# A change to a kernel

A Trainium2 kernel in raw Bass. Each change is traced through the code before it is run; then its result is given, and at the end why.

## The inputs

The reference program's inputs, by name, type and shape:

~~~text
x: float32 [64, 32, 256]
ctx_1024: float32 [64, 257, 256]
L0_xattn_Wk: float32 [256, 256]
L0_xattn_Wv: float32 [256, 256]
L0_xattn_bv: float32 [256]
L0_xattn_Wq: float32 [256, 256]
L0_xattn_bq: float32 [256]
L0_xattn_Wo: float32 [256, 256]
L0_xattn_bo: float32 [256]
L0_attn_w_qkv: float32 [256, 3072]
L0_attn_w_gate: float32 [256, 1024]
L0_attn_w_out: float32 [1024, 256]
L0_ffn_gate_w: float32 [8, 256]
L0_ffn_w1: float32 [8, 1024, 256]
L0_ffn_w2: float32 [8, 256, 1024]
L0_ffn_w3: float32 [8, 1024, 256]
~~~

## The kernel

This version passes the check below. Parts that the changes do not touch are left out, as marked.

~~~python
from contextlib import ExitStack
import numpy as np
import concourse.bass as bass
from concourse import mybir
F32 = mybir.dt.float32
F32R = mybir.dt.float32r
I32 = mybir.dt.int32
U32 = mybir.dt.uint32
ALU = mybir.AluOpType
ACT = mybir.ActivationFunctionType
AX = mybir.AxisListType
P = 128
B, T, D = 64, 32, 256
S = 257
DC = D // P
BT = P // T
NT = B // BT
KC = S // P
H, HD = 16, 64
HF = H * HD
FC = HF // P
E, HID = 8, 1024
HC = HID // P
TOP = 2
SLOT_TILES = (TOP * NT * P + E * (P - 1)) // P
SLOTS = SLOT_TILES * P
MAXT = NT
LN_EPS = 1e-5
DEN_EPS = 1e-6
C_ID = 0
C_MASK = C_ID + P
C_TWOS = C_MASK + T
C_LOW = C_TWOS + P
C_ONES = C_LOW + P
C_BATCH = C_ONES + P
C_IOTA = C_BATCH + BT
C_STEP = C_IOTA + E
C_TILE = C_STEP + MAXT
# ... lines 39 to 42 left out
C_END = C_EPS2 + 1
def constants():
# ... lines 45 to 50 left out
    c[:, C_ONES:C_ONES + P] = 1.0
    c[:, C_BATCH:C_BATCH + BT] = p[:, None] // T == np.arange(BT)[None, :]
    c[:, C_IOTA:C_IOTA + E] = np.arange(E)
    c[:, C_STEP:C_STEP + MAXT] = P * np.arange(MAXT)
# ... lines 55 to 60 left out
def wait(eng, sem, value):
    if isinstance(value, int) and value <= 0:
        return
    eng.wait_ge(sem, value)
def skewed(eng, step, first, lo, hi, last):
    for t in range(first, lo):
        step(t, t % 2)
    with eng.Fori(0, (hi - lo) // 2) as i:
        for u in range(2):
            step(lo + 2 * i + u, (lo + u) % 2)
    for t in range(hi, last):
        step(t, t % 2)
def valid(t, n):
    return not isinstance(t, int) or 0 <= t < n
def program(nc, a, out):
    with ExitStack() as ctx:
        build(nc, ctx, a, out)
def build(nc, ctx, a, out):
    BASE = 16512
    TOP_ADDR = 229344
    EXP_BYTES = 2 * DC * HID * 4
    W13_AT = TOP_ADDR - E * EXP_BYTES
    EARLY = 2
    LATE_AT = W13_AT + EARLY * EXP_BYTES
    slab = ctx.enter_context(nc.sbuf_tensor("slab", [P, (TOP_ADDR - BASE) // 4], F32))
    at = {"low": BASE, "late": LATE_AT}
    def place(name, shape, dtype=F32, where="low"):
        n = 4
        for d in shape[1:]:
            n *= d
        t = nc.alloc_sbuf_tensor_at(name, shape, dtype, offset=at[where])
        at[where] += (n + 31) // 32 * 32
        return t
# ... lines 94 to 105 left out
    gw = place("gw", [P, DC, E])
    w_out_hi = nc.alloc_sbuf_tensor_at("w_out_hi", [P, FC, D], F32R, offset=at["low"])
    w_out = place("w_out", [P, FC, D])
    shared = at["low"]
    w13 = nc.alloc_sbuf_tensor_at("w13", [P, E, 2, DC, HID], F32, offset=W13_AT)
# ... lines 111 to 114 left out
    SW = 512
    NPIECE = DC * 4 * HF // SW
# ... lines 117 to 121 left out
    stage = place("stage", [P, 2, SW], where="late")
    ctx_n = place("ctx_n", [P, 2, BT, KC, D], where="late")
    ctx_t = place("ctx_t", [P, 2, BT, DC, S])
    ctx_l = place("ctx_l", [BT, 2, D])
    bqc = place("bqc", [P, DC])
    bvc = place("bvc", [P, DC])
# ... lines 128 to 140 left out
    prob = place("prob", [P, 2, S + 3])
    p_last = place("p_last", [P, 2, BT])
    pT = place("pT", [P, 2, KC, P])
    pTl = place("pTl", [BT, 2, P])
    cn = place("cn", [P, D])
    cT = place("cT", [P, DC, P])
    zero = place("zero", [P, D])
    assert at["low"] <= W13_AT and at["late"] <= TOP_ADDR - 2 * DC * 4 * HF * 4, (at, W13_AT)
    at["low"], at["late"] = shared, LATE_AT
    att = place("att", [P, 2, FC, 2, T], where="late")
    den = place("den", [P, 2, FC * 2 * T], where="late")
    neg = place("neg", [P, 2, 512], where="late")
    ex = place("ex", [P, 2, 512], where="late")
    w_out_lo = place("w_out_lo", [P, FC, D], F32R, "late")
    goh = place("goh", [P, FC, 2 * P], F32R, "late")
    assert at["late"] <= TOP_ADDR - 2 * DC * 4 * HF * 4
    qT = place("qT", [P, FC, 2 * P])
    kT = place("kT", [P, FC, 2 * P])
    xT_hi = place("xT_hi", [P, DC, 2 * P], F32R)
    xT_lo = place("xT_lo", [P, DC, 2 * P], F32R)
    v_sb = place("v_sb", [P, 2, HF])
    gol = nc.alloc_sbuf_tensor_at("gol", [P, 2, FC, 2 * P], F32R, offset=at["low"])
    goT = place("goT", [P, 2, FC, 2 * P])
    xn2 = place("xn2", [P, 2, D])
    assert at["low"] <= W13_AT, (at, W13_AT)
    PC = 1024
# ... lines 167 to 171 left out
    IN_SLOTS = 4
# ... lines 173 to 178 left out
    both = place("both", [P, NT, E])
# ... lines 180 to 212 left out
    ps = ctx.enter_context(nc.psum_tensor("ps", [P, 8, 512], F32))
    xn_d = nc.dram_tensor("xn_d", ((NT + 1) * P, D), F32, kind="Internal").ap()
    def sem(name):
        return ctx.enter_context(nc.semaphore(name))
    l_con, l_wx, l_wo, l_z = (sem(n) for n in ("l_con", "l_wx", "l_wo", "l_z"))
    XQ = 4
# ... lines 219 to 225 left out
    (x_ln, x_tr, x_xnT, x_qk, x_qkT, x_sc, x_max, x_nmax, x_exp, x_plast, x_pt, x_pT, x_pv, x_norm, x_ct, x_cT,
     x_out, x_bias, x_x1, x_bn) = (sem("x_" + n) for n in (
         "ln", "tr", "xnT", "qk", "qkT", "sc", "max", "nmax", "exp", "plast", "pt", "pT", "pv", "norm", "ct", "cT",
         "out", "bias", "x1", "bn"))
    (a_ln, a_tr, a_hi, a_lo, a_qk, a_neg, a_e, a_qku, a_gt, a_gtu, a_v, a_vu, a_sc, a_att, a_den, a_de, a_rec, a_norm,
     a_num, a_o, a_y, a_x2, a_bn) = (sem("a_" + n) for n in (
         "ln", "tr", "hi", "lo", "qk", "neg", "e", "qk_used", "gate", "gate_used", "v", "v_used", "sc", "att", "den",
         "de", "rec", "norm", "num", "o", "y", "x2", "bn"))
    a_gh, a_gl, a_wh, a_wl, a_wr = (sem("a_" + n) for n in ("gate_hi", "gate_lo", "w_out_hi", "w_out_lo", "w_out_round"))
    g_ln, g_tr, g_xT, g_mm, g_sc, g_max, g_idx, r_step, r_d, r_e1, r_sum, r_in, r_tab, r_map, r_done = (
        sem(n) for n in ("g_ln", "g_tr", "g_xT", "g_mm", "g_sc", "g_max", "g_idx", "r_step", "r_d", "r_e1",
# ... lines 237 to 245 left out
    X_LO, X_HI = 4, 12
    @block.sync
    def _(sp):
# ... lines 249 to 256 left out
        def load(t, p):
            if not valid(t, NT):
                return
            wait(sp, x_sc, t - 1)
            sp.dma_start(ctx_t[:, p, :, :, :].rearrange("p b c s -> p (b c s)"), a["ctxT"][t, :, :]).then_inc(l_ctxT[p], 16)
            wait(sp, x_pv, t - 1)
            sp.dma_start(ctx_n[:, p, :, :, :].rearrange("p b c d -> p (b c d)"), a["ctxN"][t, :, :]).then_inc(l_ctxN[p], 16)
            sp.dma_start(ctx_l[:, p, :], a["ctxL"][t, :, :]).then_inc(l_ctxN[p], 16)
            wait(sp, s_split_lo, t - 1)
            sp.dma_start(stage[:, p, :], a["w_a"][:, bass.ds(t * SW, SW)]).then_inc(l_stage[p], 16)
        for t in range(2):
            load(t, t)
        sp.dma_start(w_out[:, :, :], a["w_out"].rearrange("(c p) n -> p c n", p=P)).then_inc(l_wo, 16)
        sp.dma_start(gw[:, :, :], a["gate"].rearrange("(c p) n -> p c n", p=P)).then_inc(l_wo, 16)
        for t in range(2, X_LO):
            load(t, t % 2)
        with sp.Fori(0, (X_HI - X_LO) // 2) as i:
            for u in range(2):
                load(X_LO + 2 * i + u, u)
        for t in range(X_HI, NT):
            load(t, t % 2)
        def load_expert(e):
            sp.dma_start(w13[:, e, :, :, :].rearrange("p w c h -> p (w c h)"), a["w13"][e, :, :]).then_inc(l_w13, 16)
        for e in range(EARLY):
            load_expert(e)
        sp.wait_ge(a_v, 4 * NT // 2)
        for e in range(E // 2, E):
            load_expert(e)
        sp.wait_ge(a_num, NT // 2)
        sp.wait_ge(a_y, NT // 2)
        for e in range(EARLY + 1, E // 2):
            load_expert(e)
        sp.wait_ge(a_x2, NT // 2)
        sp.dma_start(out[0:NT * P, :].rearrange("(t p) d -> p t d", p=P), x_all[:, :, :]).then_inc(o_init, 16)
        for q in range(XQ):
            sp.wait_ge(g_ln, (q + 1) * NT // XQ)
            ts = slice(q * NT // XQ, (q + 1) * NT // XQ)
            sp.dma_start(xn_d[ts.start * P:ts.stop * P, :].rearrange("(t p) d -> p t d", p=P), xn3[:, ts, :]).then_inc(g_keep, 16)
        sp.wait_ge(g_keep, 16 * XQ)
        sp.wait_ge(g_tr, NT)
        load_expert(EARLY)
        def load_w2(t):
            e = sp.value_load(tile_e[0:1, bass.ds(t, 1)], min_val=0, max_val=E - 1)
            for c in range(2):
                wait(sp, f_dlo, 2 * (t - 1) + c + 1)
                sp.dma_start(w2_sb[:, c * HC // 2:(c + 1) * HC // 2, :].rearrange("p c d -> p (c d)"),
                             a["w2"][bass.ds(e, 1), :, c * HC // 2 * D:(c + 1) * HC // 2 * D].rearrange("e p n -> (e p) n")).then_inc(f_w2[c], 16)
        sp.wait_ge(r_done, 1)
        load_w2(0)
        with sp.Fori(1, SLOT_TILES) as t:
            load_w2(t)
        sp.wait_ge(f_st, 16 * SLOT_TILES)
    @block.gpsimd
    def _(pool):
        pool.memset(zero[:, :], 0.0).then_inc(s_zero, 1)
# ... lines 312 to 317 left out
        with pool.Fori(0, NT // 2) as i:
            for p in range(2):
# ... lines 320 to 326 left out
                pool.tensor_tensor(lo_all[:, bass.ds(t * SW, SW)], stage[:, p, :],
                                   hi_all[:, bass.ds(t * SW, SW)].bitcast(F32), ALU.subtract).then_inc(s_split_lo, 1)
        def gather(t):
            if not valid(t, SLOT_TILES):
                return
            wait(pool, f_xtr, t)
            pool.indirect_dma_start(xs_sb[:, :], None, xn_d, bass.IndirectOffsetOnAxis(slot_row[:, t:t + 1], 0)).then_inc(f_xs, 16)
# ... lines 334 to 337 left out
        def scatter(t):
            if not valid(t, SLOT_TILES):
                return
            pool.wait_ge(f_y, t + 1)
            wait(pool, f_st, 16 * t)
            pool.indirect_dma_start(out, bass.IndirectOffsetOnAxis(slot_row[:, t:t + 1], 0), y_sb[:, :], None,
                                    compute_op=ALU.add).then_inc(f_st, 16)
# ... lines 345 to 350 left out
    def _(pe):
        def mm3(dst, l_hi, l_lo, r_hi, r_lo, first, last):
            pe.matmul(dst, l_hi, r_hi, start=first, stop=False)
            pe.matmul(dst, l_hi, r_lo, start=False, stop=False)
            return pe.matmul(dst, l_lo, r_hi, start=False, stop=last)
# ... lines 356 to 373 left out
        for ec in range(DC):
            pe.matmul(ps[:, 3, 0:D], bvb[:, ec, :], wo[:, ec, :], start=ec == 0, stop=False)
        pe.matmul(ps[:, 3, 0:D], ones[0:1, :], bor[0:1, :], start=False, stop=True).then_inc(s_mm, 1)
        pe.wait_ge(s_ev, 6)
        def tr(t, p):
            if not valid(t, NT):
                return
            wait(pe, x_ln, t + 1)
            wait(pe, x_xnT, t)
            for dc in range(DC):
                m = pe.transpose(ps[:, 2, dc * P:(dc + 1) * P], xn[:, p, dc * P:(dc + 1) * P], ident)
            m.then_inc(x_tr, 1)
        def qk(t, p):
            if not valid(t, NT):
                return
            wait(pe, x_xnT, t + 1)
            wait(pe, x_qkT, t)
            for oc in range(DC):
                for dc in range(DC):
                    m = pe.matmul(ps[:, 3, oc * P:(oc + 1) * P], m_qk[:, dc, oc * P:(oc + 1) * P], xnT[:, p, dc, :],
                                  start=dc == 0, stop=dc == DC - 1)
            m.then_inc(x_qk, 1)
        def scores(t, p):
            if not valid(t, NT):
                return
            pe.wait_ge(l_ctxT[p], 8 * (t - p) + 16)
            wait(pe, x_qkT, t + 1)
            wait(pe, x_exp, t - 1)
            for dc in range(DC):
                for b in range(BT):
                    m = pe.matmul(ps[b * T:(b + 1) * T, p, 0:S], qkT[:, p, dc, b * T:(b + 1) * T], ctx_t[:, p, b, dc, :],
                                  start=dc == 0, stop=dc == DC - 1, tile_position=(0, b * T))
            m.then_inc(x_sc, 1)
        def p_tr(t, p):
            if not valid(t, NT):
                return
            wait(pe, x_plast, t + 1)
            wait(pe, x_pT, t)
            for kc in range(KC):
                pe.transpose(ps[:, 4, kc * P:(kc + 1) * P], prob[:, p, kc * P:(kc + 1) * P], ident)
            pe.transpose(ps[0:BT, 4, KC * P:(KC + 1) * P], p_last[:, p, :], ident).then_inc(x_pt, 1)
        def pv(t, p):
            if not valid(t, NT):
                return
            wait(pe, x_pT, t + 1)
            wait(pe, x_norm, t)
            pe.wait_ge(l_ctxN[p], 16 * (t - p) + 32)
            pe.matmul(ps[:, 5, 0:D], pTl[:, p, :], ctx_l[:, p, :], start=True, stop=False, skip_group_check=True)
            for kc in range(KC):
                for b in range(BT):
                    m = pe.matmul(ps[b * T:(b + 1) * T, 5, 0:D], pT[:, p, kc, b * T:(b + 1) * T], ctx_n[:, p, b, kc, :],
                                  start=False, stop=kc == KC - 1, tile_position=(0, b * T), skip_group_check=True)
            m.then_inc(x_pv, 1)
        def c_tr(t, p):
            if not valid(t, NT):
                return
            wait(pe, x_norm, t + 1)
            wait(pe, x_cT, t)
            for dc in range(DC):
                m = pe.transpose(ps[:, 6, dc * P:(dc + 1) * P], cn[:, dc * P:(dc + 1) * P], ident)
            m.then_inc(x_ct, 1)
        def proj(t, p):
            if not valid(t, NT):
                return
            wait(pe, x_cT, t + 1)
            wait(pe, x_x1, t)
            for dc in range(DC):
                m = pe.matmul(ps[:, 7, 0:D], cT[:, dc, :], w_vo[:, dc, :], start=dc == 0, stop=dc == DC - 1)
            m.then_inc(x_out, 1)
        def xstep(t, p):
            scores(t, p)
            tr(t + 2, p)
            pv(t - 1, 1 - p)
            qk(t + 1, 1 - p)
            p_tr(t, p)
            c_tr(t - 1, 1 - p)
            proj(t - 2, p)
        skewed(pe, xstep, -2, X_LO, X_HI, NT + 2)
        NR = NT // 2
        def a_trs(r):
            if not valid(r, NR):
                return
            wait(pe, a_ln, 2 * r + 2)
            wait(pe, a_o, 4 * r - 4)
            for dc in range(DC):
                for s in range(2):
                    m = pe.transpose(ps[:, 7, dc * 2 * P + s * P:dc * 2 * P + (s + 1) * P],
                                     xn2[:, s, dc * P:(dc + 1) * P], ident)
            m.then_inc(a_tr, 1)
        def across(bank, f):
            for half in range(2):
                cols = slice(f + half * P, f + (half + 1) * P)
                for dc in range(DC):
                    m = mm3(ps[:, bank, half * 2 * P:(half + 1) * 2 * P], wa_hi[:, dc, cols], wa_lo[:, dc, cols],
                            xT_hi[:, dc, :], xT_lo[:, dc, :], dc == 0, dc == DC - 1)
            return m
        def a_qks(r, ns):
            for n in ns:
                if n < 4:
                    wait(pe, a_vu, 4 * (r - 1) + n + 1)
                else:
                    wait(pe, a_qku, 8 * r + n - 3)
                across(n % 4, (n % 2) * HF + (n // 2) * 2 * P).then_inc(a_qk, 1)
        def a_gates(r):
            for n in range(4):
                wait(pe, a_qku, 8 * r + n + 5)
                across(n, 3 * HF + n * 2 * P).then_inc(a_gt, 1)
        def a_values(r):
            for n in range(4):
                s, j = n // 2, n % 2
                wait(pe, a_gtu, 4 * r + n + 1)
                f = 2 * HF + j * 512
                for dc in range(DC):
                    m = mm3(ps[:, n, :], xT_hi[:, dc, s * P:(s + 1) * P], xT_lo[:, dc, s * P:(s + 1) * P],
                            wa_hi[:, dc, f:f + 512], wa_lo[:, dc, f:f + 512], dc == 0, dc == DC - 1)
                m.then_inc(a_v, 1)
        def a_scores(r):
            wait(pe, a_qku, 8 * r + 8)
            wait(pe, a_o, 4 * r)
            for s in range(2):
                for c in range(FC):
                    for b in range(BT):
                        tok = slice(s * P + b * T, s * P + (b + 1) * T)
                        for h in range(2):
                            rows = slice(h * HD, (h + 1) * HD)
                            m = pe.matmul(ps[b * T:(b + 1) * T, 4 + h, (s * FC + c) * T:(s * FC + c + 1) * T],
                                          kT[rows, c, tok], qT[rows, c, tok], start=True, stop=True,
                                          tile_position=(h * HD, b * T))
            m.then_inc(a_sc, 1)
        def a_dens(r):
            wait(pe, a_att, 2 * r + 2)
            for s in range(2):
                pe.matmul(ps[:, 4 + s, :], con[:, C_TWOS:C_TWOS + P], att[:, s, :, :, :].rearrange("p c h t -> p (c h t)"),
                          start=True, stop=True).then_inc(a_den, 1)
        def a_nums(r):
            wait(pe, a_norm, 2 * r + 2)
            wait(pe, a_x2, r)
            wait(pe, a_vu, 4 * r + 4)
            for s in range(2):
                for c in range(FC):
                    for h in range(2):
                        for b in range(BT):
                            rows = slice(b * T, (b + 1) * T)
                            m = pe.matmul(ps[h * HD:(h + 1) * HD, 4 + b, (2 * c + s) * T:(2 * c + s + 1) * T],
                                          v_sb[rows, s, (2 * c + h) * HD:(2 * c + h + 1) * HD], att[rows, s, c, h, :],
                                          start=True, stop=True, tile_position=(b * T, h * HD))
            m.then_inc(a_num, 1)
        def a_proj(r, u):
            wait(pe, a_gl, 4 * r + 4)
            wait(pe, a_wr, 4)
            for s in range(2):
                rows = slice(s * P, (s + 1) * P)
                for c in range(FC):
                    m = mm3(ps[:, 6, s * D:(s + 1) * D], goh[:, c, rows], gol[:, u, c, rows], w_out_hi[:, c, :], w_out_lo[:, c, :],
                            c == 0, c == FC - 1)
            m.then_inc(a_y, 1)
        def astep(r, u):
            now, before = valid(r, NR), valid(r - 1, NR)
            if now:
                wait(pe, a_lo, r + 1)
                a_qks(r, range(0, 2))
            if before:
                a_dens(r - 1)
            if now:
                a_qks(r, range(2, 8))
                a_gates(r)
            if before:
                a_nums(r - 1)
            if now:
                a_values(r)
            a_trs(r + 1)
            if before:
                a_proj(r - 1, 1 - u)
            if now:
                a_scores(r)
        a_trs(0)
        pe.wait_ge(s_split_lo, NPIECE)
        pe.wait_ge(l_wo, 32)
        for r in range(NR + 1):
            astep(r, r % 2)
        def gstep(t, p):
            if valid(t, NT):
                wait(pe, g_ln, t + 1)
                wait(pe, g_xT, t - 1)
                for dc in range(DC):
                    m = pe.transpose(ps[:, p, dc * P:(dc + 1) * P],
                                     xn3[:, t, dc * P:(dc + 1) * P], ident)
                m.then_inc(g_tr, 1)
            if valid(t - 1, NT):
                wait(pe, g_xT, t)
                wait(pe, g_sc, t - 2)
                for dc in range(DC):
                    m = pe.matmul(ps[:, 2 + 1 - p, 0:E], xT3[:, 1 - p, dc, :], gw[:, dc, :], start=dc == 0, stop=dc == DC - 1)
                m.then_inc(g_mm, 1)
        for t in range(NT + 1):
            gstep(t, t % 2)
        pe.wait_ge(r_sum, 1)
        pe.matmul(ps[:, 4, 0:NT * E], con[:, C_LOW:C_LOW + P], both[:, :, :].rearrange("p t e -> p (t e)"), start=True, stop=True)
        pe.matmul(ps[:, 5, 0:NT * E], ones, both[:, :, :].rearrange("p t e -> p (t e)"), start=True, stop=True).then_inc(r_sum, 1)
        for q in range(TOP * NT // 4):
            pe.wait_ge(r_in, q + 1)
# ... lines 575 to 579 left out
        def xtr(t):
            if not valid(t, SLOT_TILES):
                return
            wait(pe, f_xs, 16 * (t + 1))
            wait(pe, f_xl, t)
            for dc in range(DC):
                m = pe.transpose(ps[:, 6, dc * P:(dc + 1) * P], xs_sb[:, dc * P:(dc + 1) * P], ident)
            m.then_inc(f_xtr, 1)
        def up(t):
            if not valid(t, SLOT_TILES):
                return
            wait(pe, f_xl, t + 1)
            for c in range(4):
                wait(pe, f_silu if c % 2 == 0 else f_h, 2 * t - 1 + c // 2)
                wait(pe, f_ulo, 4 * t + c + 1)
                for dc in range(DC):
                    cols = slice(dc * 512, (dc + 1) * 512)
                    m = mm3(ps[:, c, :], xh[:, dc, :], xl[:, dc, :], w_hi[:, c, cols], w_lo[:, c, cols],
                            dc == 0, dc == DC - 1)
                m.then_inc(f_up, 1)
        def down(t):
# ... lines 601 to 604 left out
            for c in range(HC):
                half_ = c // (HC // 2)
                if c % (HC // 2) == 0:
                    wait(pe, f_dlo, 2 * t + half_ + 1)
                cols = slice(c % (HC // 2) * D, (c % (HC // 2) + 1) * D)
                m = mm3(ps[:, 7, 0:D], hh[:, c, :], hl[:, c, :], w_hi[:, 4 + half_, cols], w_lo[:, 4 + half_, cols],
                        c == 0, c == HC - 1)
                if c % (HC // 2) == HC // 2 - 1:
                    m.then_inc(f_dn, 1)
        def htr(t):
            if not valid(t, SLOT_TILES):
                return
            wait(pe, f_h, 2 * t + 2)
            wait(pe, f_hl, t)
            for c in range(HC):
                m = pe.transpose(ps[:, 4 + c // 4, (c % 4) * P:(c % 4 + 1) * P], h_sb[:, c * P:(c + 1) * P], ident)
            m.then_inc(f_t, 1)
        def fstep(t):
            up(t)
            xtr(t + 1)
            down(t - 1)
            htr(t)
# ... lines 627 to 634 left out
    def _(act):
        act.wait_ge(s_mm, 1)
        act.activation(m_qk[:, :, :], ps[:, 0, :].rearrange("p (c d) -> p c d", c=DC), ACT.Copy).then_inc(s_ev, 1)
        act.wait_ge(s_mm, 2)
        act.activation(c_qk[:, :], ps[:, 1, 0:DC], ACT.Copy).then_inc(s_ev, 1)
        act.wait_ge(s_mm, 3)
        act.activation(w_vo[:, :, :], ps[:, 2, :].rearrange("p (c d) -> p c d", c=DC), ACT.Copy).then_inc(s_ev, 1)
        act.wait_ge(s_mm, 4)
        act.activation(bias[:, :], ps[:, 3, 0:D], ACT.Copy).then_inc(s_ev, 3)
        def deviation(n):
            act.wait_ge(s_var, n + 1)
            act.activation(rstd[n][:, :], rstd[n][:, :], ACT.Sqrt, bias=eps[:, 0:1]).then_inc(s_sqrt, 1)
        deviation(0)
        def xT_ev(t, p):
            if not valid(t, NT):
                return
            wait(act, x_tr, t + 1)
            wait(act, x_qk, t - 1)
            act.activation(xnT[:, p, :, :], ps[:, 2, 0:D].rearrange("p (c d) -> p c d", c=DC), ACT.Copy).then_inc(x_xnT, 1)
        def qk_ev(t, p):
            if not valid(t, NT):
                return
            wait(act, x_qk, t + 1)
            wait(act, x_sc, t - 1)
            for dc in range(DC):
                m = act.activation(qkT[:, p, dc, :], ps[:, 3, dc * P:(dc + 1) * P], ACT.Identity, bias=c_qk[:, dc:dc + 1])
            m.then_inc(x_qkT, 1)
        def exp(t, p):
            if not valid(t, NT):
                return
            wait(act, x_nmax, t + 1)
            wait(act, x_pt, t - 1)
            act.activation(prob[:, p, 0:S], ps[:, p, 0:S], ACT.Exp, bias=nmx[:, p, :], scale=D ** -0.5,
                           accum_out=rs[:, p, :]).then_inc(x_exp, 1)
        def pT_ev(t, p):
            if not valid(t, NT):
                return
            wait(act, x_pt, t + 1)
            wait(act, x_pv, t - 1)
            act.activation(pT[:, p, :, :], ps[:, 4, 0:KC * P].rearrange("p (c d) -> p c d", c=KC), ACT.Copy)
            act.activation(pTl[:, p, :], ps[0:BT, 4, KC * P:(KC + 1) * P], ACT.Copy).then_inc(x_pT, 1)
        def cT_ev(t, p):
            if not valid(t, NT):
                return
            wait(act, x_ct, t + 1)
            wait(act, x_out, t)
            act.activation(cT[:, :, :], ps[:, 6, 0:D].rearrange("p (c d) -> p c d", c=DC), ACT.Copy).then_inc(x_cT, 1)
        def xstep(t, p):
            xT_ev(t + 2, p)
            exp(t, p)
            qk_ev(t + 1, 1 - p)
            pT_ev(t, p)
            cT_ev(t - 1, 1 - p)
        skewed(act, xstep, -2, X_LO, X_HI, NT + 1)
        deviation(1)
        NR = NT // 2
        def a_hi_ev(r):
            if not valid(r, NR):
                return
            wait(act, a_tr, r + 1)
            wait(act, a_v, 4 * r)
            act.activation(xT_hi[:, :, :], ps[:, 7, :].rearrange("p (c d) -> p c d", c=DC), ACT.Copy).then_inc(a_hi, 1)
        def elu_parts(r, ns):
            for n in ns:
                wait(act, a_qk, 8 * r + n + 1)
                wait(act, a_e, 8 * r + n - 1)
                act.activation(neg[:, n % 2, :], ps[:, n % 4, :], ACT.Relu, scale=-1.0).then_inc(a_neg, 1)
                wait(act, a_neg, 8 * r + n + 1)
                wait(act, a_qku, 8 * r + n - 1)
                act.activation(ex[:, n % 2, :], neg[:, n % 2, :], ACT.Exp, scale=-1.0).then_inc(a_e, 1)
        def pair(t, n):
            return t[:, 2 * n:2 * n + 2, :].rearrange("p c n -> p (c n)")
        def w_out_round():
            act.wait_ge(l_wo, 32)
            for n in range(4):
                act.activation(pair(goh, n), pair(w_out, n), ACT.Copy).then_inc(a_wh, 1)
            for n in range(4):
                act.wait_ge(a_wl, n + 1)
                act.activation(pair(w_out_hi, n), pair(goh, n).bitcast(F32), ACT.Copy).then_inc(a_wr, 1)
        def gated_hi(r, u):
            wait(act, a_o, 4 * r + 4)
            wait(act, a_y, r)
            for n in range(4):
                act.activation(pair(goh, n), pair(goT[:, u, :, :], n), ACT.Copy).then_inc(a_gh, 1)
        def den_ev(r):
            for s in range(2):
                wait(act, a_den, 2 * r + s + 1)
                act.activation(den[:, s, :], ps[:, 4 + s, :], ACT.Identity, bias=con[:, C_EPS2:C_EPS2 + 1]).then_inc(a_de, 1)
        def astep(r, u):
            now, before = valid(r, NR), valid(r - 1, NR)
            if now:
                elu_parts(r, range(0, 2))
            if before:
                den_ev(r - 1)
            if now:
                elu_parts(r, range(2, 8))
                for n in range(4):
                    wait(act, a_gt, 4 * r + n + 1)
                    wait(act, a_y, r - 1)
                    act.activation(goT[:, u, 2 * n:2 * n + 2, :].rearrange("p c n -> p (c n)"), ps[:, n, :], ACT.Tanh,
                                   scale=0.5).then_inc(a_gtu, 1)
                if before:
                    gated_hi(r - 1, 1 - u)
                for n in range(4):
                    s, j = n // 2, n % 2
                    wait(act, a_v, 4 * r + n + 1)
                    wait(act, a_num, r)
                    act.activation(v_sb[:, s, j * 512:(j + 1) * 512], ps[:, n, :], ACT.Copy).then_inc(a_vu, 1)
            elif before:
                gated_hi(r - 1, 1 - u)
            a_hi_ev(r + 1)
            if r == 0:
                w_out_round()
        a_hi_ev(0)
        for r in range(NR + 1):
            astep(r, r % 2)
        deviation(2)
        def gstep(t, p):
            wait(act, g_tr, t + 1)
            wait(act, g_mm, t - 1)
            act.activation(xT3[:, p, :, :], ps[:, p, 0:D].rearrange("p (c d) -> p c d", c=DC), ACT.Copy).then_inc(g_xT, 1)
        skewed(act, gstep, 0, 4, NT, NT)
        act.wait_ge(r_d, 1)
        act.activation(e1[:, :], dv[:, :], ACT.Exp).then_inc(r_e1, 1)
        def up_hi(t, cs, e):
            if not valid(t, SLOT_TILES):
                return
            for c in cs:
                wait(act, f_up, 4 * (t - 1) + c + 1)
                act.activation(w_hi[:, c, :].rearrange("p (c n) -> p c n", c=DC),
                               w13[:, bass.ds(e, 1), c % 2, :, c // 2 * 512:(c // 2 + 1) * 512].rearrange("p a c n -> p (a c) n"),
                               ACT.Copy).then_inc(f_uhi, 1)
        def down_hi(t):
            if not valid(t, SLOT_TILES):
                return
            for c in range(2):
                wait(act, f_w2[c], 16 * (t + 1))
                wait(act, f_dn, 2 * (t - 1) + c + 1)
                src = w2_sb[:, c * HC // 2:(c + 1) * HC // 2, :].rearrange("p c d -> p (c d)")
                act.activation(w_hi[:, 4 + c, :], src, ACT.Copy).then_inc(f_dhi, 1)
        def silu(t, j):
            if not valid(t, SLOT_TILES):
                return
            wait(act, f_up, 4 * t + 2 * j + 1)
            wait(act, f_t, t)
            act.activation(h_sb[:, j * 512:(j + 1) * 512], ps[:, 2 * j, :], ACT.Silu).then_inc(f_silu, 1)
        def x_hi(t):
            if not valid(t, SLOT_TILES):
                return
            wait(act, f_xtr, t + 1)
            wait(act, f_up, 4 * t)
            act.activation(xh[:, :, :], ps[:, 6, 0:D].rearrange("p (c d) -> p c d", c=DC), ACT.Copy).then_inc(f_xh, 1)
        def y_ev(t):
            if not valid(t, SLOT_TILES):
                return
            wait(act, f_dn, 2 * t + 2)
            wait(act, f_st, 16 * t)
            act.activation(y_sb[:, :], ps[:, 7, 0:D], ACT.Identity, scale=slot_w[:, bass.ds(t, 1)]).then_inc(f_y, 1)
        def h_hi(t):
            if not valid(t, SLOT_TILES):
                return
            wait(act, f_t, t + 1)
            act.activation(hh[:, :, :], ps[:, 4:6, :].rearrange("p a (c d) -> p (a c) d", c=4), ACT.Copy).then_inc(f_hh, 1)
        def expert(t):
            return act.value_load(tile_e[0:1, bass.ds(t, 1)], min_val=0, max_val=E - 1) if valid(t, SLOT_TILES) else None
        def fstep(t):
            e = expert(t + 1)
            silu(t, 0)
            up_hi(t + 1, (0, 1), e)
            silu(t, 1)
            up_hi(t + 1, (2,), e)
            x_hi(t + 1)
            up_hi(t + 1, (3,), e)
            down_hi(t)
            y_ev(t - 1)
            h_hi(t)
# ... lines 811 to 822 left out
    def _(dve):
        def row(t):
            return x_all[:, bass.ds(t, 1), :].rearrange("p a d -> p (a d)")
        def stats_of(t, n, done):
            dve.bn_stats(bn6[n][:, bass.ds(t, 1), :].rearrange("p a d -> p (a d)"), row(t)).then_inc(done, 1)
        def variance(n, done):
            even, odd = (lambda k: bn6[n][:, :, k]), (lambda k: bn6[n][:, :, 3 + k])
            dve.wait_ge(done, NT)
            dve.tensor_tensor(mean[n][:, :], even(1), odd(1), ALU.add).then_inc(s_part, 1)
            dve.tensor_tensor(half[:, :], even(1), odd(1), ALU.subtract).then_inc(s_part, 1)
            dve.tensor_tensor(rstd[n][:, :], even(2), odd(2), ALU.add).then_inc(s_part, 1)
            dve.wait_ge(s_part, 7 * n + 3)
# ... lines 835 to 844 left out
        def normed(dst, t, n, done):
            dve.tensor_scalar(dst, row(t), mean[n][:, bass.ds(t, 1)], rstd[n][:, bass.ds(t, 1)],
                              ALU.subtract, ALU.mult).then_inc(done, 1)
        dve.memset(eps[:, :], LN_EPS)
        for q in range(XQ):
# ... lines 850 to 857 left out
        def ln(t, p):
            if not valid(t, NT):
                return
            wait(dve, x_tr, t - 1)
            normed(xn[:, p, :], t, 0, x_ln)
        def maxes(t, p):
            if not valid(t, NT):
                return
            wait(dve, x_sc, t + 1)
            dve.reduce_max(mx[:, p, :], ps[:, p, 0:S], AX.X).then_inc(x_max, 1)
            dve.wait_ge(x_max, t + 1)
            dve.tensor_scalar(nmx[:, p, :], mx[:, p, :], -(D ** -0.5), None, ALU.mult).then_inc(x_nmax, 1)
        def last_row(t, p):
            if not valid(t, NT):
                return
            wait(dve, x_exp, t + 1)
            dve.reciprocal(rrs[:, p, :], rs[:, p, :])
            dve.tensor_scalar(p_last[:, p, :], con[:, C_BATCH:C_BATCH + BT], prob[:, p, S - 1:S], None,
                              ALU.mult).then_inc(x_plast, 1)
        def norm(t, p):
            if not valid(t, NT):
                return
            wait(dve, x_pv, t + 1)
            wait(dve, x_plast, t + 1)
            wait(dve, x_ct, t)
            dve.tensor_scalar(cn[:, :], ps[:, 5, 0:D], rrs[:, p, :], None, ALU.mult).then_inc(x_norm, 1)
        def x1(t, p):
            if not valid(t, NT):
                return
            wait(dve, x_out, t + 1)
            wait(dve, x_bias, t + 1)
            dve.tensor_tensor(row(t), ps[:, 7, 0:D], row(t), ALU.add).then_inc(x_x1, 1)
        def xstep(t, p):
            maxes(t, p)
            last_row(t, p)
            norm(t - 1, 1 - p)
            x1(t - 2, p)
            if valid(t - 2, NT):
                wait(dve, x_x1, t - 1)
            ln(t + 3, 1 - p)
            if valid(t - 2, NT):
                stats_of(t - 2, 1, x_bn)
        skewed(dve, xstep, -3, X_LO, X_HI, NT + 2)
        variance(1, x_bn)
        NR = NT // 2
        def a_lns(r):
            if not valid(r, NR):
                return
            wait(dve, a_tr, r)
            for s in range(2):
                normed(xn2[:, s, :], 2 * r + s, 1, a_ln)
        def a_lo_ev(r):
            if not valid(r, NR):
                return
            wait(dve, a_hi, r + 1)
            dve.tensor_tensor(xT_lo[:, :, :], ps[:, 7, :].rearrange("p (c d) -> p c d", c=DC), xT_hi[:, :, :].bitcast(F32),
                              ALU.subtract).then_inc(a_lo, 1)
        def masks(r):
            mask = con[:, C_MASK:C_MASK + T].rearrange("p (a b t) -> p a b t", a=1, b=1).to_broadcast([P, 2, FC, T])
            wait(dve, a_sc, r + 1)
            for h in range(2):
                dve.tensor_tensor(att[:, :, :, h, :], ps[:, 4 + h, :].rearrange("p (s c t) -> p s c t", s=2, c=FC), mask,
                                  ALU.mult).then_inc(a_att, 1)
        def elu(r, n):
            if not valid(r, NR):
                return
            wait(dve, a_e, 8 * r + n + 1)
            wait(dve, a_sc, r)
            dst = kT if n % 2 else qT
            dve.scalar_tensor_tensor(dst[:, n // 2 * 2:n // 2 * 2 + 2, :].rearrange("p c n -> p (c n)"), ps[:, n % 4, :], 0.0,
                                     ex[:, n % 2, :], ALU.max, ALU.add).then_inc(a_qku, 1)
        def recip(r, k):
            if not valid(r, NR):
                return
            s, half_ = k // 2, slice(k % 2 * 256, (k % 2 + 1) * 256)
            wait(dve, a_de, 2 * r + s + 1)
            dve.reciprocal(den[:, s, half_], den[:, s, half_]).then_inc(a_rec, 1)
        def norm_att(r):
            for s in range(2):
                wait(dve, a_rec, 4 * r + 2 * s + 2)
                a = att[:, s, :, :, :].rearrange("p c h t -> p (c h t)")
                dve.tensor_tensor(a, a, den[:, s, :], ALU.mult).then_inc(a_norm, 1)
        def gated(r, u):
            wait(dve, a_num, r + 1)
            for b in range(BT):
                g = goT[:, u, :, :].rearrange("p c (s b t) -> p (c s) b t", s=2, b=BT)[:, :, b, :]
                num = ps[:, 4 + b, :].rearrange("p (n t) -> p n t", t=T)
                dve.scalar_tensor_tensor(g, g, 1.0, num, ALU.add, ALU.mult).then_inc(a_o, 1)
        def pair(t, n):
            return t[:, 2 * n:2 * n + 2, :].rearrange("p c n -> p (c n)")
        def gated_lo(r, u):
            for n in range(4):
                wait(dve, a_gh, 4 * r + n + 1)
                dve.tensor_tensor(pair(gol[:, u, :, :], n), pair(goT[:, u, :, :], n), pair(goh, n).bitcast(F32), ALU.subtract).then_inc(a_gl, 1)
        def w_out_lows():
            for n in range(4):
                dve.wait_ge(a_wh, n + 1)
                dve.tensor_tensor(pair(w_out_lo, n), pair(w_out, n), pair(goh, n).bitcast(F32),
                                  ALU.subtract).then_inc(a_wl, 1)
        def x2(r):
            rows = x_all[:, bass.ds(2 * r, 2), :].rearrange("p a d -> p (a d)")
            wait(dve, a_y, r + 1)
            dve.tensor_tensor(rows, ps[:, 6, :], rows, ALU.add).then_inc(a_x2, 1)
        def astep(r, u):
            before = valid(r - 1, NR)
            if before:
                masks(r - 1)
            elu(r, 0)
            elu(r, 1)
            recip(r - 1, 0)
            elu(r, 2)
            recip(r - 1, 1)
            elu(r, 3)
            elu(r, 4)
            recip(r - 1, 2)
            elu(r, 5)
            elu(r, 6)
            recip(r - 1, 3)
            elu(r, 7)
            if before:
                norm_att(r - 1)
            a_lns(r + 1)
            if before:
                gated(r - 1, 1 - u)
                gated_lo(r - 1, 1 - u)
            a_lo_ev(r + 1)
            if r == 0:
                w_out_lows()
            if before:
                x2(r - 1)
                wait(dve, a_x2, r)
                for s in range(2):
                    stats_of(2 * (r - 1) + s, 2, a_bn)
        dve.wait_ge(s_split_lo, NPIECE)
        dve.wait_ge(l_z, 32)
        a_lns(0)
        a_lo_ev(0)
        for r in range(NR + 1):
            astep(r, r % 2)
        def up_lo(t, cs, e):
            if not valid(t, SLOT_TILES):
                return
            for c in cs:
                wait(dve, f_uhi, 4 * t + c + 1)
                dve.tensor_tensor(w_lo[:, c, :].rearrange("p (c n) -> p c n", c=DC),
                                  w13[:, bass.ds(e, 1), c % 2, :, c // 2 * 512:(c // 2 + 1) * 512].rearrange("p a c n -> p (a c) n"),
                                  w_hi[:, c, :].bitcast(F32).rearrange("p (c n) -> p c n", c=DC), ALU.subtract).then_inc(f_ulo, 1)
        def expert(t):
            return dve.value_load(tile_e[0:1, bass.ds(t, 1)], min_val=0, max_val=E - 1) if valid(t, SLOT_TILES) else None
        variance(2, a_bn)
        def g_lns(t, p):
            if not valid(t, NT):
                return
            normed(xn3[:, bass.ds(t, 1), :].rearrange("p a d -> p (a d)"), t, 2, g_ln)
        def pick(t, p):
            if not valid(t, NT):
                return
            wait(dve, g_mm, t + 1)
            dve.tensor_copy(sc[:, bass.ds(t, 1), :].rearrange("p a n -> p (a n)"), ps[:, 2 + p, 0:E]).then_inc(g_sc, 1)
        def gstep(t, p):
            g_lns(t + 2, p)
            pick(t, p)
# ... lines 1020 to 1028 left out
        def link(m):
            steps[0] += 1
            m.then_inc(r_step, 1)
            dve.wait_ge(r_step, steps[0])
        dve.tensor_tensor(dv[:, :], m8[:, :, 1], m8[:, :, 0], ALU.subtract).then_inc(r_d, 1)
        link(dve.tensor_copy(i8f[:, :, :], i8[:, :, :]))
        iota = con[:, C_IOTA:C_IOTA + E].rearrange("p (a e) -> p a e", a=1).to_broadcast([P, NT, E])
# ... lines 1036 to 1085 left out
        for k in range(TOP):
            half_ = slice(k * NT, (k + 1) * NT)
            dve.tensor_tensor(what[:, half_, 0, :], in_tile[:, half_, :],
                              con[:, C_ID1:C_ID1 + NT].rearrange("p (t a) -> p t a", a=1).to_broadcast([P, NT, SLOT_TILES]),
# ... lines 1090 to 1102 left out
        def down_lo(t):
            if not valid(t, SLOT_TILES):
                return
            for c in range(2):
                wait(dve, f_dhi, 2 * t + c + 1)
                src = w2_sb[:, c * HC // 2:(c + 1) * HC // 2, :].rearrange("p c d -> p (c d)")
                dve.tensor_tensor(w_lo[:, 4 + c, :], src, w_hi[:, 4 + c, :].bitcast(F32), ALU.subtract).then_inc(f_dlo, 1)
        def times(t, j):
            if not valid(t, SLOT_TILES):
                return
            wait(dve, f_up, 4 * t + 2 * j + 2)
            wait(dve, f_silu, 2 * t + j + 1)
            cols = slice(j * 512, (j + 1) * 512)
            dve.tensor_tensor(h_sb[:, cols], h_sb[:, cols], ps[:, 2 * j + 1, :], ALU.mult).then_inc(f_h, 1)
        def x_lo(t):
            if not valid(t, SLOT_TILES):
                return
            wait(dve, f_xh, t + 1)
            dve.tensor_tensor(xl[:, :, :], ps[:, 6, 0:D].rearrange("p (c d) -> p c d", c=DC), xh[:, :, :].bitcast(F32),
                              ALU.subtract).then_inc(f_xl, 1)
        def h_lo(t):
            if not valid(t, SLOT_TILES):
                return
            wait(dve, f_hh, t + 1)
            dve.tensor_tensor(hl[:, :, :], ps[:, 4:6, :].rearrange("p a (c d) -> p (a c) d", c=4), hh[:, :, :].bitcast(F32),
                              ALU.subtract).then_inc(f_hl, 1)
        def fstep(t):
            e = expert(t + 1)
            times(t, 0)
            up_lo(t + 1, (0, 1), e)
            times(t, 1)
            up_lo(t + 1, (2,), e)
            x_lo(t + 1)
            up_lo(t + 1, (3,), e)
            down_lo(t)
            h_lo(t)
# ... lines 1139 to 1145 left out
def kernel(x, ctx_1024, L0_xattn_Wk, L0_xattn_Wv, L0_xattn_bv, L0_xattn_Wq, L0_xattn_bq, L0_xattn_Wo, L0_xattn_bo,
           L0_attn_w_qkv, L0_attn_w_gate, L0_attn_w_out, L0_ffn_gate_w, L0_ffn_w1, L0_ffn_w2, L0_ffn_w3):
    import concourse.bacc as bacc
    from concourse.bass_utils import run_bass_kernel_spmd
    ctx4 = np.asarray(ctx_1024).reshape(NT, BT, S, D)
    w1, w3, w2 = (np.asarray(w) for w in (L0_ffn_w1, L0_ffn_w3, L0_ffn_w2))
    arrays = {
        "con": constants(),
        "x": np.asarray(x).reshape(NT, P, D).transpose(1, 0, 2),
        "ctxT": ctx4.transpose(0, 3, 1, 2).reshape(NT, DC, P, BT, S).transpose(0, 2, 3, 1, 4).reshape(NT, P, BT * DC * S),
        "ctxN": ctx4[:, :, :KC * P].reshape(NT, BT, KC, P, D).transpose(0, 3, 1, 2, 4).reshape(NT, P, BT * KC * D),
        "ctxL": ctx4[:, :, S - 1],
        "Wq": np.asarray(L0_xattn_Wq), "Wk": np.asarray(L0_xattn_Wk), "Wv": np.asarray(L0_xattn_Wv),
# ... lines 1159 to 1170 left out
    for name, value in arrays.items():
        value = np.ascontiguousarray(value)
        ins[f"in_{name}"] = value
        args[name] = nc.dram_tensor(f"in_{name}", value.shape, F32, kind="ExternalInput").ap()
    out = nc.dram_tensor("out_x", ((NT + 1) * P, D), F32, kind="ExternalOutput").ap()
# ... lines 1176 to 1179 left out
~~~

## The check

Each version is built for the chip and then run in the instruction-level simulator with its race detector on. The run must end, and the outputs must be finite and agree with the reference within bounds. A version can fail by a data race, a semaphore race, a deadlock, NaN or inf, wrong values, a read of memory that it has not written, or a refusal by the build. The simulator fills memory that was never written with NaN and refuses most reads of bytes that still belong to an earlier tile. The race detector takes semaphore waits and drains, with what follows from them, as order. Queue order serves between TensorE's matmuls and transposes, except in the row-tile case below; on another engine it does not order a compute instruction's write after an earlier compute instruction's read, whatever the distance. It also counts as data races, when nothing orders them, two engines on one PSUM bank and 32-partition quadrant, reads included; two matmuls from different row tiles of one tiling mode into one bank and quadrant; and two Pool instructions in which different Q7 cores both read or both write the same 16 partitions, the cores being counted from each operand's start partition. A wait on an engine's compute instruction covers its earlier compute instructions. Most reads of SBUF or PSUM bytes last written under another tensor's name are refused, padding included.

## Change 1, to the kernel above

~~~diff
--- before.py
+++ after.py
@@ -282,7 +282,7 @@
         sp.wait_ge(a_v, 4 * NT // 2)
         for e in range(E // 2, E):
             load_expert(e)
-        sp.wait_ge(a_num, NT // 2)
+        sp.wait_ge(a_num, NT)
         sp.wait_ge(a_y, NT // 2)
         for e in range(EARLY + 1, E // 2):
             load_expert(e)
@@ -454,7 +454,7 @@
             if not valid(r, NR):
                 return
             wait(pe, a_ln, 2 * r + 2)
-            wait(pe, a_o, 4 * r - 4)
+            wait(pe, a_o, 8 * r - 8)
             for dc in range(DC):
                 for s in range(2):
                     m = pe.transpose(ps[:, 7, dc * 2 * P + s * P:dc * 2 * P + (s + 1) * P],
@@ -478,55 +478,56 @@
             for n in range(4):
                 wait(pe, a_qku, 8 * r + n + 5)
                 across(n, 3 * HF + n * 2 * P).then_inc(a_gt, 1)
-        def a_values(r):
-            for n in range(4):
-                s, j = n // 2, n % 2
+        def a_values(r, s):
+            for j in range(2):
+                n = 2 * s + j
                 wait(pe, a_gtu, 4 * r + n + 1)
                 f = 2 * HF + j * 512
                 for dc in range(DC):
                     m = mm3(ps[:, n, :], xT_hi[:, dc, s * P:(s + 1) * P], xT_lo[:, dc, s * P:(s + 1) * P],
                             wa_hi[:, dc, f:f + 512], wa_lo[:, dc, f:f + 512], dc == 0, dc == DC - 1)
                 m.then_inc(a_v, 1)
-        def a_scores(r):
+        def a_scores(r, s):
             wait(pe, a_qku, 8 * r + 8)
-            wait(pe, a_o, 4 * r)
-            for s in range(2):
-                for c in range(FC):
-                    for b in range(BT):
-                        tok = slice(s * P + b * T, s * P + (b + 1) * T)
-                        for h in range(2):
-                            rows = slice(h * HD, (h + 1) * HD)
-                            m = pe.matmul(ps[b * T:(b + 1) * T, 4 + h, (s * FC + c) * T:(s * FC + c + 1) * T],
-                                          kT[rows, c, tok], qT[rows, c, tok], start=True, stop=True,
-                                          tile_position=(h * HD, b * T))
-            m.then_inc(a_sc, 1)
+            wait(pe, a_o, 8 * r)
+            for c in range(FC):
+                for b in range(BT):
+                    tok = slice(s * P + b * T, s * P + (b + 1) * T)
+                    for h in range(2):
+                        rows = slice(h * HD, (h + 1) * HD)
+                        m = pe.matmul(ps[b * T:(b + 1) * T, 4 + h, (s * FC + c) * T:(s * FC + c + 1) * T],
+                                      kT[rows, c, tok], qT[rows, c, tok], start=True, stop=True,
+                                      tile_position=(h * HD, b * T))
+            if s == 1:
+                m.then_inc(a_sc, 1)
         def a_dens(r):
             wait(pe, a_att, 2 * r + 2)
             for s in range(2):
                 pe.matmul(ps[:, 4 + s, :], con[:, C_TWOS:C_TWOS + P], att[:, s, :, :, :].rearrange("p c h t -> p (c h t)"),
                           start=True, stop=True).then_inc(a_den, 1)
-        def a_nums(r):
-            wait(pe, a_norm, 2 * r + 2)
+        def a_nums(r, s):
+            wait(pe, a_norm, 2 * r + s + 1)
             wait(pe, a_x2, r)
             wait(pe, a_vu, 4 * r + 4)
-            for s in range(2):
-                for c in range(FC):
-                    for h in range(2):
-                        for b in range(BT):
-                            rows = slice(b * T, (b + 1) * T)
-                            m = pe.matmul(ps[h * HD:(h + 1) * HD, 4 + b, (2 * c + s) * T:(2 * c + s + 1) * T],
-                                          v_sb[rows, s, (2 * c + h) * HD:(2 * c + h + 1) * HD], att[rows, s, c, h, :],
-                                          start=True, stop=True, tile_position=(b * T, h * HD))
+            wait(pe, a_o, 8 * r + 4 * s)
+            for c in range(FC):
+                for h in range(2):
+                    for b in range(BT):
+                        rows = slice(b * T, (b + 1) * T)
+                        m = pe.matmul(ps[h * HD:(h + 1) * HD, 4 + b, (s * FC + c) * T:(s * FC + c + 1) * T],
+                                      v_sb[rows, s, (2 * c + h) * HD:(2 * c + h + 1) * HD], att[rows, s, c, h, :],
+                                      start=True, stop=True, tile_position=(b * T, h * HD))
             m.then_inc(a_num, 1)
-        def a_proj(r, u):
-            wait(pe, a_gl, 4 * r + 4)
+        def a_proj(r, u, s):
+            wait(pe, a_o, 8 * r + 8)
+            wait(pe, a_gl, 4 * r + 2 * s + 2)
             wait(pe, a_wr, 4)
-            for s in range(2):
-                rows = slice(s * P, (s + 1) * P)
-                for c in range(FC):
-                    m = mm3(ps[:, 6, s * D:(s + 1) * D], goh[:, c, rows], gol[:, u, c, rows], w_out_hi[:, c, :], w_out_lo[:, c, :],
-                            c == 0, c == FC - 1)
-            m.then_inc(a_y, 1)
+            rows = slice(s * P, (s + 1) * P)
+            for c in range(FC):
+                m = mm3(ps[:, 6, s * D:(s + 1) * D], goh[:, c, rows], gol[:, u, c, rows], w_out_hi[:, c, :], w_out_lo[:, c, :],
+                        c == 0, c == FC - 1)
+            if s == 1:
+                m.then_inc(a_y, 1)
         def astep(r, u):
             now, before = valid(r, NR), valid(r - 1, NR)
             if now:
@@ -537,15 +538,17 @@
             if now:
                 a_qks(r, range(2, 8))
                 a_gates(r)
-            if before:
-                a_nums(r - 1)
-            if now:
-                a_values(r)
+            for s in range(2):
+                if before:
+                    a_nums(r - 1, s)
+                if now:
+                    a_values(r, s)
             a_trs(r + 1)
-            if before:
-                a_proj(r - 1, 1 - u)
-            if now:
-                a_scores(r)
+            for s in range(2):
+                if before:
+                    a_proj(r - 1, 1 - u, s)
+                if now:
+                    a_scores(r, s)
         a_trs(0)
         pe.wait_ge(s_split_lo, NPIECE)
         pe.wait_ge(l_wo, 32)
@@ -711,11 +714,13 @@
             for n in range(4):
                 act.wait_ge(a_wl, n + 1)
                 act.activation(pair(w_out_hi, n), pair(goh, n).bitcast(F32), ACT.Copy).then_inc(a_wr, 1)
-        def gated_hi(r, u):
-            wait(act, a_o, 4 * r + 4)
+        def gated_hi(r, u, s):
+            wait(act, a_o, 8 * r + 4 * s + 4)
             wait(act, a_y, r)
-            for n in range(4):
-                act.activation(pair(goh, n), pair(goT[:, u, :, :], n), ACT.Copy).then_inc(a_gh, 1)
+            rows = slice(s * P, (s + 1) * P)
+            for k in range(2):
+                cs = slice(4 * k, 4 * k + 4)
+                act.activation(goh[:, cs, rows], goT[:, u, cs, rows], ACT.Copy).then_inc(a_gh, 1)
         def den_ev(r):
             for s in range(2):
                 wait(act, a_den, 2 * r + s + 1)
@@ -733,15 +738,14 @@
                     wait(act, a_y, r - 1)
                     act.activation(goT[:, u, 2 * n:2 * n + 2, :].rearrange("p c n -> p (c n)"), ps[:, n, :], ACT.Tanh,
                                    scale=0.5).then_inc(a_gtu, 1)
+            for s in range(2):
                 if before:
-                    gated_hi(r - 1, 1 - u)
-                for n in range(4):
-                    s, j = n // 2, n % 2
-                    wait(act, a_v, 4 * r + n + 1)
-                    wait(act, a_num, r)
-                    act.activation(v_sb[:, s, j * 512:(j + 1) * 512], ps[:, n, :], ACT.Copy).then_inc(a_vu, 1)
-            elif before:
-                gated_hi(r - 1, 1 - u)
+                    gated_hi(r - 1, 1 - u, s)
+                if now:
+                    for j in range(2):
+                        wait(act, a_v, 4 * r + 2 * s + j + 1)
+                        wait(act, a_num, 2 * (r - 1) + s + 1)
+                        act.activation(v_sb[:, s, j * 512:(j + 1) * 512], ps[:, 2 * s + j, :], ACT.Copy).then_inc(a_vu, 1)
             a_hi_ev(r + 1)
             if r == 0:
                 w_out_round()
@@ -937,18 +941,21 @@
                 wait(dve, a_rec, 4 * r + 2 * s + 2)
                 a = att[:, s, :, :, :].rearrange("p c h t -> p (c h t)")
                 dve.tensor_tensor(a, a, den[:, s, :], ALU.mult).then_inc(a_norm, 1)
-        def gated(r, u):
-            wait(dve, a_num, r + 1)
+        def gated(r, u, s):
+            wait(dve, a_num, 2 * r + s + 1)
             for b in range(BT):
-                g = goT[:, u, :, :].rearrange("p c (s b t) -> p (c s) b t", s=2, b=BT)[:, :, b, :]
-                num = ps[:, 4 + b, :].rearrange("p (n t) -> p n t", t=T)
+                g = goT[:, u, :, s * P + b * T:s * P + (b + 1) * T]
+                num = ps[:, 4 + b, s * FC * T:(s + 1) * FC * T].rearrange("p (c t) -> p c t", t=T)
                 dve.scalar_tensor_tensor(g, g, 1.0, num, ALU.add, ALU.mult).then_inc(a_o, 1)
         def pair(t, n):
             return t[:, 2 * n:2 * n + 2, :].rearrange("p c n -> p (c n)")
-        def gated_lo(r, u):
-            for n in range(4):
-                wait(dve, a_gh, 4 * r + n + 1)
-                dve.tensor_tensor(pair(gol[:, u, :, :], n), pair(goT[:, u, :, :], n), pair(goh, n).bitcast(F32), ALU.subtract).then_inc(a_gl, 1)
+        def gated_lo(r, u, s):
+            rows = slice(s * P, (s + 1) * P)
+            for k in range(2):
+                cs = slice(4 * k, 4 * k + 4)
+                wait(dve, a_gh, 4 * r + 2 * s + k + 1)
+                dve.tensor_tensor(gol[:, u, cs, rows], goT[:, u, cs, rows], goh[:, cs, rows].bitcast(F32),
+                                  ALU.subtract).then_inc(a_gl, 1)
         def w_out_lows():
             for n in range(4):
                 dve.wait_ge(a_wh, n + 1)
@@ -978,8 +985,9 @@
                 norm_att(r - 1)
             a_lns(r + 1)
             if before:
-                gated(r - 1, 1 - u)
-                gated_lo(r - 1, 1 - u)
+                for s in range(2):
+                    gated(r - 1, 1 - u, s)
+                    gated_lo(r - 1, 1 - u, s)
             a_lo_ev(r + 1)
             if r == 0:
                 w_out_lows()
~~~

### Trace

1. Hunks, in order.
   - SP: `a_num` target goes from 8 to 16 (NT = 16, NR = 8).
   - `a_trs`: `a_o` target 4r-4 becomes 8r-8 (bank 7).
   - `a_values`, `a_scores`, `a_nums`, `a_proj` are split by s. Nums columns become (s*FC+c)*T in banks 4 to 7, with a new wait on `a_o` 8r+4s and `a_norm` at 2r+s+1. Proj (bank 6) gains `a_o` 8r+8 and waits for `a_gl` 4r+2s+2. `a_sc` and `a_y` are raised only at s == 1.
   - PE `astep` interleaves the halves.
   - ACT: `gated_hi` per s on `goh`, `goT`; the v evacuation is interleaved, with `a_num` at 2(r-1)+s+1.
   - DVE: `gated`, `gated_lo` per s on `goT`, `gol`, `goh`, banks 4 to 7.

2. Counts per round. `a_num`: 2, 16 in total. `a_o`: 4 per half, 8 per round, 64 in total. `a_gh` and `a_gl`: two k per half, still 4. `a_v`, `a_vu`: n = 2s+j, the same order, still 4. `a_sc`, `a_y`: still 1. SP's 16 equals the `a_num` total and its `a_y` 8 is unchanged. Every printed wait on `a_o` or `a_num` was rescaled. No count is left over.

3. Do nums and gated agree on layout? For s = 1, c = 3, h = 1, b = 2, the matmul writes partitions 64..127, bank 6, columns 352..383. `gated` with b = 2, s = 1 takes columns 256..511 as (c t); c = 3 gives 96..127 inside that slice, hence 352..383. It meets `goT[:, u, 3, 192:224]`, the token slice of s = 1, b = 2. Both operands are [128, 8, 32]. One tensor input is PSUM and the other SBUF, which is legal for VectorE. Values agree.

4. Does `a_nums(r, 0)` overwrite bank 5 before ACT's second `den_ev` has read it, now that it waits only for `a_norm` 2r+1? The first norm waits for `a_rec` 4r+2 only. But DVE's `recip(r, 2)` executes `wait(dve, a_de, 2 * r + s + 1)` with s = 1, so 2r+2, before `norm_att` is issued. The norm that raises `a_norm` to 2r+1 therefore follows both bank reads, and PE follows it. The operands `att[:, 0]` are final after that norm, and half 1 waits for 2r+2.

5. Does PE write banks 4 to 7 while DVE reads them? `gated(r, 0)` reads all four after `a_num` 2r+1. PE next runs `a_values(r+1, 0)` on banks 0 and 1, then `a_nums(r, 1)`, held by `wait(pe, a_o, 8 * r + 4 * s)` = 8r+4, the end of `gated(r, 0)`. `gated(r, 1)` then reads the same banks while PE is on banks 2 and 3. The following transposes into bank 7 are `a_trs(r+2)`, waiting for 8(r+2)-8 = 8r+8; the projection into bank 6 waits for 8r+8; `a_scores(r+1, s)` in banks 4 and 5 waits for 8(r+1). In the last step (r = 8) transposes and scores are absent, and the projection still waits for `a_o` 64.

6. Bank 6 and bank 7 on entry to nums: bank 6 was read by `x2(r-1)`, covered by `a_x2` at r. Bank 7 was read by ACT and DVE for round r+1; PE's `wait(pe, a_lo, r + 1)` at the start of that step is behind both, because `a_lo` follows `a_hi`. Within nums, row tile b has its own bank 4+b, and in scores row tile h has bank 4+h, so no two row tiles of one mode share a bank.

7. Accumulation: projection half 0 finishes in columns 0..255 of bank 6 before half 1 starts. The Trainium skill's PSUM page states that `first_mm` clears bits and not data, so half 0's sum stays. Half 1 of nums and scores likewise only adds columns. `x2` waits for `a_y`, raised on half 1's last matmul, which covers half 0; `masks` has the same cover from `a_sc`.

8. `gol` is allocated at the offset of `goT`, so `gated_lo` overwrites `goT` in place. Can half 0 destroy bytes half 1 still needs under the name `goT`? Half 0 touches columns 0..127 of each c and half 1 columns 128..255; the bytes are disjoint. Within a half, ACT's read of k = 0 is complete at `a_gh` 4r+2s+1, k = 1 at one more, exactly the value DVE waits for. DVE's own earlier reads in `gated` reach the overwrite through `a_o`, ACT, `a_gh`. PE reads `gol` rows of s after `a_gl` 4r+2s+2.

9. Reuse of `goh`: `gated_hi(r, ., s)` waits for `a_y` r. That comes from projection half 1 of round r-1, which waited for `a_gl` 4(r-1)+4 = 4r, so both PE and DVE readers are done. While DVE or PE reads half 0, ACT writes only half 1's columns. At r = 0 `goh` also served as scratch for `w_out`: DVE's reads are closed by `a_wl`, and ACT's own reads by the `a_neg` wait in the next step's `elu_parts`, on a later ACT instruction. `goT[u]` is rewritten by Tanh only after `a_y` r-1, covering the round of the same parity.

10. `v_sb[:, s]`: ACT writes round r after `a_num` 2(r-1)+s+1, which is nums half s of round r-1. At r = 0 the targets are -1 and 0, skipped. Nums half 0 waits for all of `a_vu` 4r+4. The next `a_qks` on banks 0 to 3 wait for the same `a_vu` indices as before.

11. Deadlock, at r = 1. PE: nums(0,0) gives `a_num` 1; DVE gated gives `a_o` 4; ACT `gated_hi` gives `a_gh` 2; DVE `gated_lo` gives `a_gl` 2 and waits for `a_num` 2. PE meanwhile does values(1,0), whose `a_gtu` came earlier, then nums(0,1) at `a_o` 4. ACT evacuates v half 0 and waits for `a_o` 8; DVE supplies it; ACT gives `a_gh` 4 and DVE `a_gl` 4. PE does values(1,1), `a_trs(2)` (`a_ln` 6 was raised before gated), proj half 0, scores half 0 (`a_qku` 16 already there), proj half 1, scores half 1. `a_wr` 4 was raised in ACT's step 0. A middle round, r = 4, repeats this with `a_num` 7, 8 and `a_o` 28, 32. At r = 8 the chain is `a_num` 15, `a_o` 60, `a_gh` 30, then 16, 64, 32. No cycle.

12. Builder legality: `goh[:, cs, rows]`, `gol` and `goT` slices are [128, 4, 128], with three access dimensions, partition start 0, F32R written by ACT or DVE as before; `bitcast` keeps the element size. No new allocation. Reuse of `att`, `den` and late memory by SP loads remains behind the final `a_num` and `a_y`.

13. Forecast: a pass. The riskiest new access is PE's half 1 of nums into banks DVE reads for half 0; `wait(pe, a_o, 8 * r + 4 * s)` closes it. The in-place `gol` over `goT` comes next, closed by the column split and `a_gh`. What remains open is only the printed lines' silence on omitted code.

Verdict before the run: it passes the check (chance of passing: 90 in 100).

### Result

The version passed the check. It also gave the right result on a Trainium2 chip.

## Why change 1 passed

A near version failed with a data race:

~~~text
PsumBankConflict: PSUM bank conflict (core 0): DVE READ(ps) and the earlier PE WRITE(ps) both use PSUM bank 6, partitions 0-31, and nothing orders them: the earlier instruction is PE instruction #3971 and engine DVE is only synchronized with PE instructions through #3953.
Prior Instruction I-5029 :  PE Matmult out=[dt.float32@ps_set+3072:[[4096, 128], [1, 256]]] in=[dt.float32r@w_out_hi_67_set+256:[[2048, 128], [1, 256]], dt.float32r@gol_113_set+256:[[4096, 128], [1, 128]]] start_tensor_calc=False stop_tensor_calc=False tile_size=(128, 128) tile_position=(0, 0) 
[cut]
~~~

From that version to this one:

~~~diff
--- before.py
+++ after.py
@@ -520,4 +520,5 @@
             m.then_inc(a_num, 1)
         def a_proj(r, u, s):
+            wait(pe, a_o, 8 * r + 8)
             wait(pe, a_gl, 4 * r + 2 * s + 2)
             wait(pe, a_wr, 4)
~~~

The weakest place is `a_proj(r, u, 0)`. It writes bank 6, which is also `ps[:, 4 + b, :]` for b = 2, and DVE's `gated(r, u, 1)` reads that bank just after `gated_lo(r, u, 0)`. The `a_gl` target for half 0, 4r + 2, is met before that read, so it does not order the two. The added `wait(pe, a_o, 8 * r + 8)` does, since `a_o` reaches 8r + 8 only after all eight `gated` instructions.

The near version lacks that line. In most steps `a_trs` hides the gap: in step R it waits for `a_o` 8R, the same value for round R − 1. But `a_trs(8)` is not valid, so steps 7 and 8 are bare.

The message fits step 7. `ps_set+3072` is bank 6, column 0; `gol_113_set+256` is u = 0, c = 1, so r = 6, s = 0. From #3953 to #3971 are 18 instructions: the 12 matmuls of `a_values(7, 1)` and the first six of the projection. DVE was thus synchronized only through the last matmul of `a_nums(6, 1)`. The reader is likely `gated(6, 0, 1)` at b = 2.

The deciding rule, from the message and the Trainium skill's PSUM page: two engines on one bank and quadrant need an order.

The trace in hindsight. The forecast was right. Step 5 decided it: "the projection into bank 6 waits for 8r+8", with 64 in the last round. That is the line the near version lacks. Counts recomputed: `a_num` 16, `a_o` 64, the r = 8 chain 15, 60, 30, then 16, 64, 32.

Step 13 ranked half 1 of nums as the riskiest access, while the near run shows the projection's half 0 into bank 6. Step 5 gave `a_trs(r+2)` the same value, 8r+8, and noted that transposes are absent at r = 8, but it did not say that they are absent in step 7 too; the new line matters only in steps 7 and 8. The pass settles the open doubt about omitted code for the checker; the chip gave the right result too.

To carry over. When a stage is split into halves that share PSUM banks, check each early-half write against the other half's reads of that bank, and check the first and last trips, where a neighbouring wait that hid the gap is skipped.
